# A change to a kernel

A Trainium2 kernel in raw Bass. Each change is traced through the code before it is run; then its result is given, and at the end why.

## The inputs

From the reference program:

~~~python
kernel_name = 'mk_flamingo_gated_d4_seqx_r4_97f1f4'
~~~

The reference program's inputs, by name, type and shape:

~~~text
x: float32 [2, 1024, 256]
ctx_1024: float32 [2, 77, 256]
mask_Bx1x1xS2_fk0: float32 [2, 1, 1, 77]
mask_BxS2_bf1: bool [2, 77]
mask_BxS2_bk0: bool [2, 77]
g_xattn: float32 [4]
g_ffn: float32 [4]
L0_xattn_Wq: float32 [256, 256]
L0_xattn_bq: float32 [256]
L0_xattn_Wk: float32 [256, 256]
L0_xattn_bk: float32 [256]
L0_xattn_Wv: float32 [256, 256]
L0_xattn_bv: float32 [256]
L0_xattn_Wo: float32 [256, 256]
L0_xattn_bo: float32 [256]
L0_ffn_routing_token: float32 [256]
L0_ffn_light_gamma: float32 [256]
L0_ffn_light_w1: float32 [256, 128]
L0_ffn_light_b1: float32 [128]
L0_ffn_light_w2: float32 [128, 256]
L0_ffn_light_b2: float32 [256]
L0_ffn_heavy_gamma: float32 [256]
L0_ffn_heavy_w1: float32 [256, 1024]
L0_ffn_heavy_b1: float32 [1024]
L0_ffn_heavy_w2: float32 [1024, 256]
L0_ffn_heavy_b2: float32 [256]
L1_xattn_g_x: float32 [256]
L1_xattn_b_x: float32 [256]
L1_xattn_g_l: float32 [256]
L1_xattn_b_l: float32 [256]
L1_xattn_Wq: float32 [256, 1024]
L1_xattn_Wkv: float32 [256, 2048]
L1_xattn_Wout: float32 [1024, 256]
L1_xattn_g_o: float32 [256]
L1_xattn_b_o: float32 [256]
L1_ffn_w1: float32 [1024, 256]
L1_ffn_conv_w: float32 [1024, 1, 3]
L1_ffn_conv_b: float32 [1024]
L1_ffn_w2: float32 [256, 1024]
L2_xattn_Wq: float32 [256, 256]
L2_xattn_bq: float32 [256]
L2_xattn_Wk: float32 [256, 256]
L2_xattn_bk: float32 [256]
L2_xattn_Wv: float32 [256, 256]
L2_xattn_bv: float32 [256]
L2_xattn_Wo: float32 [256, 256]
L2_xattn_bo: float32 [256]
L2_ffn_wg: float32 [8, 256]
L2_ffn_bg: float32 [8]
L2_ffn_Wgate: float32 [8, 1024, 256]
L2_ffn_Wup: float32 [8, 1024, 256]
L2_ffn_Wdown: float32 [8, 256, 1024]
L3_xattn_ln_x_g: float32 [256]
L3_xattn_ln_x_b: float32 [256]
L3_xattn_ln_l_g: float32 [256]
L3_xattn_ln_l_b: float32 [256]
L3_xattn_q_gamma: float32 [64]
L3_xattn_k_gamma: float32 [64]
L3_xattn_W_q: float32 [256, 256]
L3_xattn_W_kv: float32 [256, 512]
L3_xattn_W_out: float32 [256, 256]
L3_xattn_b_out: float32 [256]
L3_ffn_ln1_w: float32 [256]
L3_ffn_ln1_b: float32 [256]
L3_ffn_w_qkv: float32 [256, 768]
L3_ffn_w_proj: float32 [256, 256]
L3_ffn_ln2_w: float32 [256]
L3_ffn_ln2_b: float32 [256]
L3_ffn_gate_w: float32 [256, 8]
L3_ffn_gate_b: float32 [8]
L3_ffn_w1: float32 [8, 256, 1024]
L3_ffn_w2: float32 [8, 1024, 256]
~~~

## The kernel

This version passes the check below. Parts that the changes do not touch are left out, as marked.

~~~python
from contextlib import ExitStack
import concourse.bass as bass
from concourse import mybir
import numpy as np
P = 128
B, S, D = 2, 1024, 256
TOK = B * S
KD = D // P
NT = S // P
TT = TOK // P
CH = 512
NC = TOK // CH
CT = CH // P
SC = 77
# ... lines 15 to 29 left out
    def add(self, ins):
        self.n += 1
        ins.then_inc(self.sem, 1)
    def wait(self, passed=None):
        if passed is None:
            self.eng.wait_ge(self.sem, self.base + self.n)
        else:
            pause(self.eng, self.sem, self.base + self.n, passed)
# ... lines 38 to 46 left out
class Consts:
    def __init__(self, nc):
        self.nc, self.taken = nc, []
    def semaphore(self, name):
        self.taken.append(self.nc.alloc_semaphore(name))
# ... lines 52 to 60 left out
def setup(nc, ctx, io):
    c = Consts(nc)
    def sb(name, shape, dt=F32):
        return ctx.enter_context(nc.sbuf_tensor(name, shape, dt))
# ... lines 65 to 75 left out
    io["slots_in"] = nc.dram_tensor("slots_in", (slot_tiles(2) * SLOTS, D), F32, kind="Internal").ap()
    io["slots_out"] = nc.dram_tensor("slots_out", (slot_tiles(2) * SLOTS, D), F32, kind="Internal").ap()
# ... lines 78 to 107 left out
def norm_stats(nc, dve, step, x, stats, mv, n, parts=P):
# ... lines 109 to 113 left out
def norm_apply(nc, dve, step, out, x, mv, rstd, std, n, parts=P):
# ... lines 115 to 120 left out
def plan16(n_kt, cross):
    units, look = 16, 2 if cross else 1
    paces = (2,) if cross else (2, 3, 3, 2, 2, 2, 2, 0)
    if cross:
        jobs = {(0, 0): [("q", 0, 2)], (2, 0): [("q", 0, 3)], (3, 0): [("xt", 1, 0)], (4, 0): [("xt", 1, 1), ("q", 1, 0)], (6, 0): [("q", 1, 1)],
                (8, 0): [("q", 1, 2), ("wo", 0, 0)], (9, 0): [("wo", 0, 1)], (10, 0): [("q", 1, 3)], (15, 0): [("wo", 1, 0)]}
        norm_at = 2
    else:
        jobs = {(5, 1): [("xt", 1, 0)], (5, 3): [("xt", 1, 1)], (5, 5): [("v", 1, 0)], (6, 1): [("v", 1, 1)], (6, 3): [("q", 1, 0)], (6, 5): [("k", 1, 0)],
# ... lines 130 to 135 left out
    events, slot, ring = [], 0, 0
    def job(kind, *at):
        nonlocal slot
        events.append((kind, slot, *at))
        slot += 1
    def maxima(u, steps):
        nonlocal ring
        for k in steps:
            events.append(("max", ring, u, k))
            ring += 2
# ... lines 146 to 197 left out
    at = {(e[2], e[3]): e[1] for e in events if e[0] == "scores"}
    return [(e[0], at[e[2], e[3]], e[2], e[3]) if e[0] == "values" else e for e in events]
def attention16(nc, c, name, x_in, x_out, w, gate, ctx_t=None, mask=None, ln=None, twice=False, slots=None):
    QUADS, RING, PROBS = 4, 3, 3
# ... lines 202 to 210 left out
    with ExitStack() as ctx:
        def sb(n, shape, dt=F32):
            return ctx.enter_context(nc.sbuf_tensor(f"{name}_{n}", shape, dt))
        slot_ps = ctx.enter_context(nc.psum_tensor(f"{name}_slot", [P, 4, 512], F32))
        ring = ctx.enter_context(nc.psum_tensor(f"{name}_ring", [P, RING, 512], F32))
# ... lines 216 to 226 left out
        Q, Qb = sb("Q", [P, QUADS, S]), sb("Qb", [P, QUADS, S], BF16)
        K, Kb = sb("K", [P, QUADS, nk]), sb("Kb", [P, QUADS, nk], BF16)
# ... lines 229 to 271 left out
        def _(pool):
# ... lines 273 to 285 left out
            if slots is not None:
                pool.dma_start(slots.rearrange("(n p) d -> p n d", p=P),
                               c.zeros[:].unsqueeze(1).broadcast_to([P, slots.shape[0] // P, D])).then_inc(c.cleared, 16)
# ... lines 289 to 292 left out
            for e in plan:
                if e[0] in ("q", "k"):
                    low_terms(*e)
                if e[0] == "kc":
                    pool.wait_ge(s["slot_done"], e[1] + 1)
                    pool.tensor_copy(Kb[:], K[:]).then_inc(s["low_ready"], 1)
# ... lines 299 to 305 left out
        def _(pe):
# ... lines 307 to 354 left out
            def maxima(r, u, k):
                b, q, h = parts_of(u)
                free_banks(r, 2)
                if k == 0:
                    pe.wait_ge(s["low_ready"], max(low_at["q", b, q], low_at["kc" if cross else ("k", b, q)]))
                for t in (range(4) if cross else [k // 4]):
                    at = h * CH + t * P
                    for e in range(2):
                        j = 2 * (k % 2 if cross else k // 2 % 2) + e
                        rows = slice(32 * j, 32 * j + 32)
                        bank = ring[:, (r + e) % RING, :]
                        out, keys = (bank[:, t * P:t * P + SC], slice(b * SC, b * SC + SC)) if cross else (bank, slice(k % 2 * CH, k % 2 * CH + CH))
                        last = nc.tensor.matmul(out, Qb[rows, q, at:at + P], Kb[rows, q, keys], start=True, stop=True, tile_position=(32 * j, 0))
                last.then_inc(s["max_psum"], 1)
# ... lines 369 to 374 left out
            def scores(m, u, i):
# ... lines 376 to 380 left out
                at = b * SC if cross else i * P
                for j in range(4):
                    rows = slice(32 * j, 32 * j + 32)
                    last = nc.tensor.matmul(slot_ps[0:kw, (m + j // 2) % 2 * 2 + j % 2, :], K[rows, q, at:at + kw], Q[rows, q, h * CH:(h + 1) * CH],
# ... lines 385 to 408 left out
            for e in plan:
# ... lines 410 to 419 left out
                elif e[0] == "max":
                    maxima(*e[1:])
# ... lines 422 to 430 left out
        def _(act):
            def deviations(b):
                act.wait_ge(s["var_ready"], b * rounds + 1)
                nc.scalar.activation(std[:, b, :], mv[:, b, :, 1], ACT.Sqrt, bias=c.eps[:, 0:1]).then_inc(s["std_ready"], 1)
                if twice:
                    act.wait_ge(s["var_ready"], b * rounds + 2)
                    nc.scalar.activation(std2[:, b, :], var2[:, b, :], ACT.Sqrt, bias=c.eps[:, 0:1]).then_inc(s["std_ready"], 1)
            def context_keys(m):
                act.wait_ge(s["slot_ready"], m + 1)
                for q in range(QUADS):
                    ins = nc.scalar.activation(K[:, q, :], slot_ps[:, q // 3, q % 3 * nk:q % 3 * nk + nk], ACT.Identity, bias=bqk[:, 4 + q:5 + q])
                ins.then_inc(s["slot_done"], 1)
            def context_values(m):
                act.wait_ge(s["slot_ready"], m + 1)
                nc.scalar.activation(V[0:SC, :, 0, :], slot_ps[0:SC, m % 2 * 2:m % 2 * 2 + 2, :], ACT.Copy).then_inc(s["slot_done"], 1)
            def turn_x(m, b, k):
# ... lines 447 to 449 left out
                else:
                    ins = nc.scalar.activation(xT[:, k, :], s2[m % 2], ACT.Copy)
                ins.then_inc(s["slot_done"], 1)
            def project(kind, m, b, q):
                act.wait_ge(s["slot_ready"], m + 1)
                if kind == "q":
                    ins = nc.scalar.activation(Q[:, q, :], s2[m % 2], ACT.Identity, bias=bqk[:, q:q + 1], scale=0.25)
                else:
                    ins = nc.scalar.activation(K[:, q, :], s2[m % 2], ACT.Identity, bias=bqk[:, 4 + q:5 + q])
                ins.then_inc(s["slot_done"], 1)
            def project_values(m, b, half):
                act.wait_ge(s["slot_ready"], m + 1)
                nc.scalar.activation(V[:, b, 4 * half:4 * half + 4, :].rearrange("p t (h d) -> p (t h) d", d=32)[:, :, 0:16],
                                     s2[m % 2].rearrange("p (h d) -> p h d", d=16), ACT.Copy).then_inc(s["slot_done"], 1)
# ... lines 464 to 470 left out
            def keep_sums(u):
# ... lines 472 to 474 left out
                nc.scalar.activation(raw[u % 2][:], pv[:], ACT.Copy).then_inc(s["raw_ready"], 1)
            def project_out(m, b, half):
# ... lines 477 to 479 left out
                if gate is None:
                    ins = nc.scalar.activation(res[:], s2[m % 2], ACT.Copy)
                else:
                    ins = nc.scalar.activation(res[:], s2[m % 2], ACT.Copy, scale=c.gates[:, gate:gate + 1])
# ... lines 484 to 515 left out
        def _(dve):
            step, div = Tally(dve, s["norm_step"]), Tally(dve, s["div_step"])
            def statistics(b):
# ... lines 519 to 528 left out
                step.add(nc.vector.reciprocal(rstd[:, b, :], std[:, b, :]))
                step.wait()
                if twice:
# ... lines 532 to 535 left out
                    step.add(nc.vector.reciprocal(rstd2[:, b, :], std2[:, b, :]))
# ... lines 537 to 548 left out
            def maxima(r, u, k, seen):
                dve.wait_ge(s["max_psum"], seen)
                for e in range(2):
                    bank = ring[:, (r + e) % RING, :]
                    if cross:
                        j = 2 * (k % 2) + e
                        ins = nc.vector.tensor_reduce(W[:, u % W_BUFS, :, 32 * j + 16:32 * j + 17], bank.rearrange("p (t n) -> p t n", t=4)[:, :, 0:SC],
                                                      AX.X, ALU.max)
                    else:
                        col = k // 4 * 4 + 2 * (k // 2 % 2) + e
                        ins = nc.vector.tensor_reduce(halves[:, k % 2, col:col + 1], bank, AX.X, ALU.max)
                    ins.then_inc(s["ring_done"], 1)
            def turn(r, u):
# ... lines 562 to 571 left out
                at = slice(h * CH, (h + 1) * CH)
                nc.vector.scalar_tensor_tensor(Q[:, q, at], ring[:, r % RING, :], -1.0, Q[:, q, at], ALU.mult, ALU.add).then_inc(s["shifted"], 1)
                dve.wait_ge(s["shifted"], u + 1)
                dve.sem_inc(s["ring_done"], 1)
            def divide(u):
# ... lines 577 to 583 left out
                div.add(nc.vector.reciprocal(inv[:], turned[:].rearrange("p (c r) -> p c r", r=32)[:, :, 16]))
                div.wait()
                div.add(nc.vector.transpose(rsum[:], inv[:].unsqueeze(2).broadcast_to([P, CH // 32, 32])))
# ... lines 587 to 595 left out
            for e in plan:
# ... lines 597 to 606 left out
                elif e[0] == "max":
                    seen += 1
                    maxima(*e[1:], seen)
                elif e[0] == "turn":
                    turn(*e[1:])
                elif e[0] == "divide":
                    divide(e[1])
                elif e[0] == "wo":
# ... lines 615 to 623 stand in the diff
        nonlocal slot
        events.append((kind, slot, *at))
        slot += 1
    def maxima(n):
        nonlocal ring, n_max, n_turn
        for at, k, after in waiting[:n]:
            events.append(("max", ring, at, k, n_max))
            ring, n_max = ring + 2, n_max + 1
            if after is not None:
                events.append(("tops", n_turn, at, *after))
                ready.append((n_turn, at, *after))
                n_turn += 1
        del waiting[:n]
    def turn(n):
        for at in ready[:n]:
            job("turn", *at)
        del ready[:n]
    def sums(at, h):
        nonlocal ring
        events.append(("sums", ring, at, h))
        ring += 1
    def steps(at, ts, after):
        ks = [k for t in ts for k in (2 * t, 2 * t + 1)] + [2 * NT + t // 4 for t in ts[::4]]
        return [(at, k, after if k == ks[-1] else None) for k in ks]
    def close(at, h):
        if at % pairs == pairs - 1:
            events.append(("close", None, at // pairs * 2 + h))
    events += [("cnorm", None), ("norm", None, 0)]
    job("cx")
    events.append(("norm", None, 1))
    job("xt", 0)
# ... lines 655 to 661 stand in the diff
    maxima(8)
    turn(1)
    for at in range(phases):
        more = at + 1 < phases
# ... lines 666 to 681 stand in the diff
                    if h and left > 0:
                        maxima(1)
                        left -= 1
                else:
                    for kt in (2 * g - 2, 2 * g - 1):
                        events.append(("value", None, at, h, kt))
                    if left > 0:
                        maxima(1)
# ... lines 690 to 702 stand in the diff
                    if left > 0:
                        maxima(1)
                        left -= 1
                if at == 0 and g == 4:
                    job("xt", 2 + h)
                if at == 0 and g == 2:
                    events.append(("norm", None, 2 + h))
                if g == 2 and 1 <= at <= 2:
                    events.append(("bias", None, 2 * at - 2 + h))
        assert not waiting and not ready
    end = (phases - 1, 1)
    events.append(("value", None, *end, NT))
    sums(*end)
    job("wo", *end)
    close(*end)
    return events
def cross64(nc, c, name, x_in, x_out, w_qkv, w_o, gate, ctx_in, mask, mask_t, ln, rms=None, out_ln=None, out_b=None):
    PAIRS = w_qkv.shape[0]
    U = B * PAIRS
    n_keys = S + SC
    KT = NT + 1
# ... lines 724 to 726 left out
    CW = 96
    plan = plan64(PAIRS, rms is not None)
    jobs = [e for e in plan if e[0] in ("cx", "xt", "q", "k", "c", "qs", "ks", "cs", "v")]
    projected = {e[0:1] + e[2:]: n + 1 for n, e in enumerate(jobs)}
    slot_of = {e[0:1] + e[2:]: e[1] for e in jobs}
# ... lines 732 to 735 left out
    with ExitStack() as ctx:
        def sb(n, shape, dt=F32):
            return ctx.enter_context(nc.sbuf_tensor(f"{name}_{n}", shape, dt))
        x, lT = sb("x", [P, TT, D]), sb("lT", [P, KD, TOK])
        slots = ctx.enter_context(nc.psum_tensor(f"{name}_slots", [P, 4, 512], F32))
        ring = ctx.enter_context(nc.psum_tensor(f"{name}_ring", [P, RING, 512], F32))
# ... lines 742 to 744 left out
        cx = sb("cx", [SC, B, D])
# ... lines 746 to 748 left out
        power = sb("power", [P, S // 32])
        cstats, cmv, csize = sb("cstats", [SC, B, 6]), sb("cmv", [SC, B, 2]), sb("csize", [SC, B])
        cT = sb("cT", [P, KD, B * SC])
# ... lines 752 to 754 left out
        Q, K = [sb(f"Q{i}", [P, S]) for i in range(2)], [sb(f"K{i}", [P, KT * P]) for i in range(2)]
        V = [sb(f"V{i}", [P, KT, P]) for i in range(2)]
        Qb, Kb = [sb(f"Qb{i}", [P, S], BF16) for i in range(2)], [sb(f"Kb{i}", [P, n_keys], BF16) for i in range(2)]
# ... lines 758 to 766 left out
        mask_in, mask_col = sb("mask_in", [1, B * SC], U8), sb("mask_col", [SC, B], U8)
        mrow, mcol = sb("mrow", [P, B, 4, SC], BF16), sb("mcol", [P, B])
        ob = sb("ob", [P, D])
        rest = [(wo, w_o), (ob, row_tile(out_b if out_ln is None else out_ln[1], P))]
        if out_ln is not None:
            og = sb("og", [P, D])
            ostats, omv = sb("ostats", [P, CT, 6]), sb("omv", [P, CT, 2])
            osize, olean = sb("osize", [P, CT]), sb("olean", [P, CT])
            rest.append((og, row_tile(out_ln[0], P)))
# ... lines 776 to 782 stand in the diff
                 "cvar_ready csize_ready var_ready size_ready pool_step xn_ready proj_done slot_done0 slot_done1 q_ready k_ready kc_ready qb_ready kb_ready kcb_ready "
                 "max_psum ring_done top_ready turn_step w_ready turn_psum score_psum value_done pool_added raw_ready sums_ready div_step root_turned root_ready root_step "
                 "wo_psum acc_ready close_step ovar_ready olean_ready acc_normed bias_added scaled stored dve_step")
        s = {n: c.semaphore(f"{name}_{n}") for n in names.split()}
        x_loaded, out_ready = [[c.semaphore(f"{name}_{n}{i}") for i in range(NC)] for n in ("x_loaded", "out_ready")]
# ... lines 788 to 800 left out
        def _(sp):
# ... lines 802 to 806 left out
            sp.dma_start(cx[:], ctx_in.rearrange("(b p) d -> p b d", p=SC)).then_inc(s["c_loaded"], 16)
# ... lines 808 to 810 left out
            sp.dma_start(mask_in[:], mask.rearrange("b n -> (b n)").unsqueeze(0)).then_inc(s["mask_loaded"], 16)
# ... lines 812 to 825 left out
        def _(pool):
            for i in range(2):
                pool.memset(V[i][:, NT, :], 0.0).then_inc(s["rows_set"], 1)
                pool.memset(K[i][:, n_keys:], 0.0).then_inc(s["rows_set"], 1)
# ... lines 830 to 832 left out
            if rms is not None:
                pool.memset(sq[2][:], 0.0).then_inc(s["rows_set"], 1)
            step = Tally(pool, s["pool_step"])
            step.add(pool.memset(power[:], -0.5))
            step.wait()
            if rms is not None:
                pool.wait_ge(s["rest_loaded"], n_rest)
                step.add(pool.tensor_scalar(gam[:, 0:1], gam[:, 0:1], 0.125, None, ALU.mult))
# ... lines 841 to 843 left out
                return pool.tensor_scalar(to, to, -1.0, None, ALU.mult)
            def norm(n):
                pool.wait_ge(s["var_ready"], n + 1)
                step.add(pool.tensor_scalar(size[:, n, :], mv[:, n, :, 1], 1.0 + EPS, EPS * EPS, ALU.mult, ALU.add))
                step.wait()
# ... lines 849 to 860 stand in the diff
                if out_ln is not None:
                    pool.tensor_scalar(og[:], og[:], c.gates[:, gate:gate + 1], None, ALU.mult).then_inc(s["gates_ready"], 1)
            def add_bias(n):
                pool.wait_ge(s["gates_ready"], 2 if out_ln is not None else 1)
                pool.wait_ge(s["xn_ready"], n + 1)
                chunk = x[:, n * CT:(n + 1) * CT, :]
                pool.tensor_tensor(chunk, chunk, ob[:].unsqueeze(1).broadcast_to([P, CT, D]), ALU.add).then_inc(s["bias_added"], 1)
            def close(n):
# ... lines 869 to 872 left out
                step.add(pool.tensor_tensor(osize[:], osize[:], power[:, 0:CT], ALU.pow))
# ... lines 874 to 878 left out
                pool.tensor_tensor(part, part, og[:].unsqueeze(1).broadcast_to([P, CT, D]), ALU.mult).then_inc(s["scaled"], 1)
# ... lines 880 to 882 left out
            for e in plan:
# ... lines 884 to 887 left out
                elif e[0] == "cnorm":
                    pool.wait_ge(s["cvar_ready"], 1)
                    step.add(pool.tensor_scalar(csize[:], cmv[:, :, 1], EPS, None, ALU.add))
                    step.wait()
# ... lines 892 to 899 stand in the diff
                    m, at, h, kt = e[1:]
                    n = item(at, h, kt)
                    g = 2 * at + h
                    if kt == 1:
# ... lines 904 to 914 left out
        def _(pe):
            pe.wait_ge(s["rows_set"], rows_total)
            def turn_context(m):
                out = slot_free(pe, m)
                pe.wait_ge(s["cx_ready"], 1)
                for k in range(KD):
                    for b in range(B):
                        last = nc.tensor.transpose(out[:, k * CH + b * P:k * CH + b * P + SC], cx[:, b, k * P:(k + 1) * P], c.ident[0:SC, 0:SC])
# ... lines 923 to 930 left out
            def project(kind, m, at):
# ... lines 932 to 943 left out
                elif kind in ("qs", "ks", "cs"):
                    j = "qkc".index(kind[0])
                    slot_used(pe, slot_of[kind[0], at])
                    for cols in ([slice(0, CW)] if kind == "cs" else [slice(0, HALF), slice(HALF, S)]):
                        last = nc.tensor.matmul(out[:, cols], c.half64[:], sq[j][:, cols], start=True, stop=True)
                elif kind == "c":
                    if at == 0:
                        slot_used(pe, slot_of["cx",])
                    here = slice(b * SC, (b + 1) * SC)
                    for k in range(KD):
                        nc.tensor.matmul(out[:, 0:SC], wi[:, 1, k, :], cT[:, k, here], start=k == 0, stop=k == KD - 1)
                    for k in range(KD):
                        last = nc.tensor.matmul(out[0:SC, CH:CH + P], cT[:, k, here], wi[:, 2, k, :], start=k == 0, stop=k == KD - 1)
# ... lines 957 to 962 left out
            def max_step(u, at, k, seen):
                t, h = divmod(k, 2)
                i = at % 2
                if k == 0:
                    if rms is None:
                        for kind in ("q", "k"):
                            slot_used(pe, slot_of[kind, at])
                    else:
                        for n in ("qb_ready", "kb_ready"):
                            pe.wait_ge(s[n], at + 1)
                if t == NT:
                    pe.wait_ge(s["kcb_ready"], at + 1)
# ... lines 975 to 978 left out
                if t < NT:
                    for e in range(2):
                        d = slice(64 * e, 64 * e + 64)
                        last = nc.tensor.matmul(ring[:, (u + e) % RING, :], Qb[i][d, t * P:(t + 1) * P], Kb[i][d, h * CH:(h + 1) * CH],
                                                start=True, stop=True, tile_position=(64 * e, 0))
                else:
                    for e in range(2):
                        d = slice(64 * e, 64 * e + 64)
                        out = ring[:, (u + e) % RING, :].rearrange("p (t n) -> p t n", t=4)[:, :, 0:SC]
                        nc.tensor.matmul(out, ones_b[d, :], mrow[d, at // PAIRS, :, :], start=True, stop=False, tile_position=(64 * e, 0))
                    for n in range(4):
                        for e in range(2):
                            d = slice(64 * e, 64 * e + 64)
                            last = nc.tensor.matmul(ring[:, (u + e) % RING, n * P:n * P + SC], Qb[i][d, (4 * h + n) * P:(4 * h + n + 1) * P],
                                                    Kb[i][d, S:n_keys], start=False, stop=n == 3, tile_position=(64 * e, 0))
                last.then_inc(s["max_psum"], 1)
            def turn(m, n, lo, hi):
                out = slot_free(pe, m)
                pe.wait_ge(s["w_ready"], n + 1)
                for t in range(lo, hi):
# ... lines 999 to 1002 left out
            def score(m, at, h, kt):
                i = at % 2
                if h == 0 and kt == 0:
                    for n in ("q_ready", "k_ready"):
                        pe.wait_ge(s[n], at + 1)
                if h == 0 and kt == NT:
                    pe.wait_ge(s["kc_ready"], at + 1)
                out = slot_free(pe, m)
                for e in range(2):
                    d = slice(64 * e, 64 * e + 64)
                    nc.tensor.matmul(out[:, e * HALF:(e + 1) * HALF], K[i][d, kt * P:(kt + 1) * P], Q[i][d, h * HALF:(h + 1) * HALF],
# ... lines 1014 to 1017 left out
                for e in range(2):
                    d = slice(64 * e, 64 * e + 64)
# ... lines 1020 to 1050 left out
            for e in plan:
# ... lines 1052 to 1057 left out
                elif e[0] == "turn":
                    m, n, at, lo, hi = e[1:]
                    turn(m, n, lo, hi)
# ... lines 1061 to 1068 left out
                elif e[0] in ("q", "k", "c", "qs", "ks", "cs", "v"):
                    project(*e)
        @block.scalar
        def _(act):
# ... lines 1073 to 1080 left out
            def keep_context(m):
                act.wait_ge(s["ln_loaded"], 16)
                act.wait_ge(s["proj_done"], projected["cx",])
                for k in range(KD):
                    for b in range(B):
                        ins = nc.scalar.activation(cT[:, k, b * SC:(b + 1) * SC], s2[m % 2][:, k * CH + b * P:k * CH + b * P + SC], ACT.Identity,
# ... lines 1087 to 1094 left out
            def evacuate(kind, m, at):
                ps, i = s2[m % 2], at % 2
                act.wait_ge(s["proj_done"], projected[kind, at])
                if rms is not None and kind in ("q", "k", "c"):
                    j = "qkc".index(kind)
                    cols = slice(0, SC) if kind == "c" else slice(0, S)
                    nc.scalar.activation(raw_in[j][:, cols], ps[:, cols], ACT.Copy)
                    ins = nc.scalar.activation(sq[j][:, cols], ps[:, cols], ACT.Square, scale=0.125)
                    if kind == "c":
                        ins = nc.scalar.activation(V[i][0:SC, NT, :], ps[0:SC, CH:CH + P], ACT.Copy)
                elif kind == "q":
                    nc.scalar.activation(Q[i][:], ps, ACT.Copy, scale=0.125).then_inc(s["q_ready"], 1)
                    ins = nc.scalar.activation(Qb[i][:], ps, ACT.Copy, scale=0.125)
                elif kind == "k":
                    nc.scalar.activation(K[i][:, 0:S], ps, ACT.Copy).then_inc(s["k_ready"], 1)
                    ins = nc.scalar.activation(Kb[i][:, 0:S], ps, ACT.Copy)
                elif kind == "c":
                    nc.scalar.activation(K[i][:, S:n_keys], ps[:, 0:SC], ACT.Copy).then_inc(s["kc_ready"], 1)
                    nc.scalar.activation(Kb[i][:, S:n_keys], ps[:, 0:SC], ACT.Copy).then_inc(s["kcb_ready"], 1)
                    ins = nc.scalar.activation(V[i][0:SC, NT, :], ps[0:SC, CH:CH + P], ACT.Copy)
# ... lines 1115 to 1131 stand in the diff
                    part = acc[:, n * CT + t, :]
                    ins = nc.scalar.activation(part, part, ACT.Identity, scale=osize[:, t:t + 1], bias=olean[:, t:t + 1])
                ins.then_inc(s["acc_normed"], 1)
            def exponentials(m, at, h, kt):
# ... lines 1136 to 1149 left out
            for e in plan:
                if e[0] == "score":
                    exponentials(*e[1:])
                elif e[0] == "turn":
                    m, n, at, lo, hi = e[1:]
                    cols = slice(lo * P, hi * P)
                    act.wait_ge(s["turn_psum"], n + 1)
                    nc.scalar.activation(shift[at % 2][:, cols], s2[m % 2][:, cols], ACT.Copy).then_inc(slot_done[m % 2], 1)
                elif e[0] == "norm":
                    normalise(e[2])
                elif e[0] == "cx":
                    keep_context(e[1])
                elif e[0] == "xt":
                    keep_x(*e[1:])
# ... lines 1164 to 1170 stand in the diff
        def _(dve):
            step, turn_step, div = Tally(dve, s["dve_step"]), Tally(dve, s["turn_step"]), Tally(dve, s["div_step"])
            root_step, closing = Tally(dve, s["root_step"]), Tally(dve, s["close_step"])
            step.add(nc.vector.memset(mcol[:], -1e30))
# ... lines 1175 to 1188 left out
            def masks():
                dve.wait_ge(s["mask_loaded"], 32)
                step.wait()
                for e in range(2):
                    ins = nc.vector.tensor_scalar(mrow[64 * e:64 * e + 1], mask_in[:].rearrange("p (b n) -> p b n", b=B).unsqueeze(2).broadcast_to([1, B, 4, SC]),
                                                  1e30, -1e30, ALU.mult, ALU.add)
                ins.then_inc(s["mrow_ready"], 1)
                nc.vector.tensor_scalar(mcol[0:SC, :], mask_col[:], 1e30, -1e30, ALU.mult, ALU.add).then_inc(s["mrow_ready"], 1)
# ... lines 1197 to 1205 left out
                ins.then_inc(s["var_ready"], 1)
            def turn_roots(kind, m, at):
                j = ("qs", "ks", "cs").index(kind)
                dve.wait_ge(s["proj_done"], projected[kind, at])
# ... lines 1210 to 1223 stand in the diff
                    dve.wait_ge(s["top_ready"], len([e for e in turns if e[2] < at]))
                dve.wait_ge(s["max_psum"], seen + 1)
                for e in range(2):
                    bank = ring[:, (u + e) % RING, :]
                    if t < NT:
                        ins = nc.vector.tensor_reduce(tops[:, e * NT + t, h:h + 1], bank, AX.X, ALU.max)
                    else:
                        ins = nc.vector.tensor_reduce(tops[:, e * NT + 4 * h:e * NT + 4 * h + 4, 2:3],
                                                      bank.rearrange("p (t n) -> p t n", t=4)[:, :, 0:SC], AX.X, ALU.max)
                    ins.then_inc(s["ring_done"], 1)
            def turn(n, at, lo, hi, used):
                tiles = [a.rearrange("p (e t) k -> p e t k", e=2)[:, :, lo:hi, :] for a in (tops[:], W[:])]
                high = top[:].rearrange("p (e t) -> p e t", e=2)[:, :, lo:hi]
# ... lines 1237 to 1250 left out
            def divide(u, at, h):
# ... lines 1252 to 1258 left out
                div.add(nc.vector.reciprocal(inv[:], turned[:].rearrange("p (c r) -> p c r", r=32)[:, :, 0]))
                div.wait()
                div.add(nc.vector.transpose(bank, inv[:].unsqueeze(2).broadcast_to([P, HALF // 32, 32])))
# ... lines 1262 to 1275 left out
            def close(n, m):
# ... lines 1277 to 1290 left out
                if n == NC - 1:
                    dve.wait_ge(s["gates_ready"], 2)
                    dve.wait_ge(s["acc_normed"], n + 1)
                    nc.vector.tensor_tensor(part, part, og[:].unsqueeze(1).broadcast_to([P, CT, D]), ALU.mult).then_inc(s["scaled"], 1)
# ... lines 1295 to 1299 left out
            for e in plan:
# ... lines 1301 to 1303 left out
                    norm(e[2])
                    if e[2] == 1:
                        masks()
                elif e[0] == "cx":
                    apply_context()
# ... lines 1309 to 1315 stand in the diff
                elif e[0] == "tops":
                    turn(*e[1:], used)
                elif e[0] == "value" and e[4] == NT:
                    keep_raw(e[2], e[3])
                elif e[0] == "sums":
# ... lines 1321 to 1326 left out
def normed(nc, ctx, c, name, x_in, mode="plain", ln=None, outs=(), token=None, keep_xn=False):
    keep = Kept()
    def sb(n, shape, dt=F32):
        return ctx.enter_context(nc.sbuf_tensor(f"{name}_{n}", shape, dt))
    keep.x = x = sb("x", [P, TT, D])
    with ExitStack() as inner:
        def tmp(n, shape, dt=F32):
# ... lines 1334 to 1336 left out
        if mode == "rms":
# ... lines 1338 to 1365 left out
        def _(dve):
            step = Tally(dve, s["step"])
            for n in range(NC):
                ts = range(n * CT, (n + 1) * CT)
                cols = slice(n * CT, (n + 1) * CT)
# ... lines 1371 to 1378 left out
                step.add(nc.vector.reciprocal(rstd[:, cols], std[:, cols]))
# ... lines 1380 to 1389 left out
                if mode == "twice":
# ... lines 1391 to 1397 left out
                    step.add(nc.vector.reciprocal(rstd[:, cols], scale[:, cols]))
# ... lines 1399 to 1403 left out
                if mode == "rms":
# ... lines 1405 to 1417 left out
                    step.add(nc.vector.reciprocal(scale[:, cols], scale[:, cols]))
# ... lines 1419 to 1423 left out
                else:
# ... lines 1425 to 1429 left out
                    step.add(nc.vector.reciprocal(scale[:, cols], size[:, cols]))
# ... lines 1431 to 1448 left out
        def _(act):
            if n_cst:
                act.wait_ge(s["cst_loaded"], 16 * n_cst)
            def root(n):
                cols = slice(n * CT, (n + 1) * CT)
                act.wait_ge(s["var_ready"], n + 1)
                nc.scalar.activation(std[:, cols], mv[:, cols, 1], ACT.Sqrt, bias=c.eps[:, 0:1]).then_inc(s["std_ready"], 1)
                if mode == "twice":
                    act.wait_ge(s["sq_ready"], n + 1)
                    nc.scalar.activation(scale[:, cols], mv[:, cols, 1], ACT.Sqrt, bias=c.eps[:, 0:1]).then_inc(s["len_ready"], 1)
                if mode == "rms":
                    act.wait_ge(s["sq_ready"], n + 1)
                    nc.scalar.activation(scale[:, cols], size[:, cols], ACT.Sqrt).then_inc(s["len_ready"], 1)
            root(0)
            for n in range(NC):
                if n + 1 < NC:
                    root(n + 1)
                act.wait_ge(s["turned_ready"], n + 1)
                for i, (dst, off) in enumerate(outs):
                    for k in range(KD):
                        d = dst[:, k, n * CH:(n + 1) * CH]
                        if ln is None:
                            nc.scalar.activation(d, turned[:, n, k, :], ACT.Copy)
                        elif off:
                            nc.scalar.activation(d, turned[:, n, k, :], ACT.Identity, scale=lnw[:, k, 0:1], bias=lnw[:, k, 1:2])
                        else:
                            nc.scalar.activation(d, turned[:, n, k, :], ACT.Copy, scale=lnw[:, k, i:i + 1])
    return keep
def route_tokens(nc, ctx, c, name, route, scratch):
    n_iter, k_eff = 50, min(256 * 9.0 / 8.0, S)
    log_k = float(np.log(np.float32(k_eff)))
    def keep(n, shape, dt=F32):
        return ctx.enter_context(nc.sbuf_tensor(f"{name}_{n}", shape, dt))
    t_col, t_all = keep("t_col", [P, P]), keep("t_all", [P, TOK])
    e_col, before = keep("e_col", [P, TT]), keep("before", [P, 2 * S])
    with ExitStack() as inner:
        def tmp(n, shape, dt=F32):
# ... lines 1486 to 1499 left out
        def wide(v):
            return v[:].unsqueeze(2).broadcast_to([P, B, NT])
# ... lines 1502 to 1535 left out
        def _(dve):
# ... lines 1537 to 1543 left out
            with dve.Fori(0, n_iter - 1) as i:
                dve.wait_ge(s["na_ready"], i + 1)
                nc.vector.tensor_tensor(sbm[:], r3, wide(na), ALU.min).then_inc(s["loop_step"], 1)
                nc.vector.tensor_tensor(top[:], best_all[:], na[:], ALU.min).then_inc(s["loop_step"], 1)
                dve.wait_ge(s["loop_step"], i * 2 + 2)
                nc.vector.tensor_tensor(sbm[:], sbm[:], wide(top), ALU.subtract).then_inc(s["sbm_ready"], 1)
# ... lines 1550 to 1556 left out
            tail.add(nc.vector.tensor_tensor(t3, r3, wide(na), ALU.subtract))
# ... lines 1558 to 1564 left out
    t_col, t_all, e_col, before = scores
# ... lines 1566 to 1582 left out
def ffn0(nc, c, name, x_in, x_out, gate, io):
    DH = io["l0_w1h"].shape[1]
    MH = DH // P
    with ExitStack() as ctx:
        def sb(n, shape, dt=F32):
            return ctx.enter_context(nc.sbuf_tensor(f"{name}_{n}", shape, dt))
# ... lines 1589 to 1652 left out
        def _(dve):
# ... lines 1654 to 1656 left out
            with dve.Fori(0, NC) as n:
# ... lines 1658 to 1662 left out
                nc.vector.tensor_tensor(yh[:], out_h[:], b2h[:].unsqueeze(1).broadcast_to([P, CT, D]), ALU.add).then_inc(s["out_free"], 1)
# ... lines 1664 to 1673 left out
def ffn1(nc, c, name, x_in, x_out, gate, io):
    DH = io["l1_w1"].shape[1]
    MH = DH // P
    with ExitStack() as ctx:
        def sb(n, shape, dt=F32):
            return ctx.enter_context(nc.sbuf_tensor(f"{name}_{n}", shape, dt))
# ... lines 1680 to 1750 left out
        def _(act):
            act.wait_ge(s["row_ps"], 1)
            act.wait_ge(s["tern_ready"], 2)
            nc.scalar.activation(row[:].rearrange("p b n -> p (b n)"), outf, ACT.Copy, scale=mean[:, 0:1]).then_inc(s["row_ready"], 1)
# ... lines 1755 to 1846 left out
def moe(nc, c, name, x_in, x_out, gate, top, io, w, ln=None, base=None):
# ... lines 1848 to 1858 left out
    with ExitStack() as ctx:
        def sb(n, shape, dt=F32):
            return ctx.enter_context(nc.sbuf_tensor(f"{name}_{n}", shape, dt))
# ... lines 1862 to 1877 left out
        at, at_row = sb("at", [P, top, TT]), sb("at_row", [P, top, TT], U32)
# ... lines 1879 to 1907 left out
        def _(sp):
# ... lines 1909 to 1912 left out
            def load(first, i):
                sp.dma_start(xg[i][:], slots_in[bass.ds(first, SLOTS), :].rearrange("(t p) d -> p t d", p=P)).then_inc(s[f"xg_loaded{i}"], 16)
            def store(first, i):
                sp.dma_start(slots_out[bass.ds(first, SLOTS), :].rearrange("(t p) d -> p t d", p=P), y[i][:]).then_inc(s[f"y_stored{i}"], 16)
# ... lines 1917 to 2047 left out
        def _(dve):
# ... lines 2049 to 2070 left out
            if top > 1:
                nc.vector.tensor_tensor(wt[:], lg[:], lead[:].unsqueeze(2).broadcast_to([P, TT, E]), ALU.subtract).then_inc(s["shift_ready"], 1)
# ... lines 2073 to 2187 left out
def kernel(**inputs):
# ... lines 2189 to 2195 left out
    for n, v in arrays.items():
        v = np.ascontiguousarray(v)
        feed[f"in_{n}"] = v
        io[n] = nc.dram_tensor(f"in_{n}", v.shape, mybir.dt.from_np(v.dtype), kind="ExternalInput").ap()
    io["out"] = nc.dram_tensor("out_0", (TOK, D), F32, kind="ExternalOutput").ap()
    for i in range(8):
        io[f"x{i}"] = nc.dram_tensor(f"x_{i}", (TOK, D), F32, kind="Internal").ap()
# ... lines 2203 to 2207 left out
def program(nc, io):
    with ExitStack() as ctx:
        c = setup(nc, ctx, io)
        io["scratch"] = nc.dram_tensor("scratch", (TT, P), F32, kind="Internal").ap()
# ... lines 2212 to 2225 left out
        cross64(nc, c, "l3x", io["x5"], io["x6"], io["l3_qkv"], io["l3_wo"], 3, io["ctx"], io["mask3"], io["mask3_t"], io["l3_ln"],
                    rms=io["l3_gam"], out_b=io["l3_bo"])
# ... lines 2228 to 2280 left out
~~~

## The check

Each version is built for the chip and then run in the instruction-level simulator with its race detector on. The run must end, and the outputs must be finite and agree with the reference within bounds. A version can fail by a data race, a semaphore race, a deadlock, NaN or inf, wrong values, a read of memory that it has not written, or a refusal by the build. The simulator fills memory that was never written with NaN and refuses most reads of bytes that still belong to an earlier tile.

## Change 1, to the kernel above

~~~diff
--- before.py
+++ after.py
@@ -615,9 +615,9 @@
                     add_residual(*e[1:])
 def plan64(pairs, rms):
     phases = B * pairs
-    jobs = {0: ["q", "k", "c"], 1: ["qs", "ks", "cs"] if rms else [], 2: ["v"]}
-    first = 2 if rms else 1
-    caps = ((4, 2, 2 if rms else 4, 4, 2), (3, 2, 3, 4, 0) if rms else (2, 2, 3, 2, 0))
+    jobs = {(0, 0): ["q", "k"], (0, 1): ["c", "qs", "ks", "cs"]} if rms else {(0, 0): ["q"], (0, 1): ["c"], (1, 0): ["k"]}
+    jobs[2, 1] = ["v"]
+    caps = ((4, 2, 4, 4, 2), (3, 2, 3, 4, 0) if rms else (2, 2, 3, 2, 0))
     events, slot, ring, n_max, n_turn = [], 0, 0, 0, 0
     waiting, ready = [], []
     def job(kind, *at):
@@ -655,7 +655,8 @@
     job("xt", 1)
     for kind in ("q", "k", "c") + (("qs", "ks", "cs") if rms else ()):
         job(kind, 0)
-    events += [("root", None, kind, 0) for kind in ("qs", "ks", "cs") if rms]
+    if rms:
+        events += [("root", None, 0), ("low", None, 0)]
     waiting += steps(0, range(0, 4), (0, 4)) + steps(0, range(4, NT), (4, NT))
     maxima(4)
     job("v", 0)
@@ -666,16 +667,25 @@
         for h in range(2):
             last = (at, 0) if h else (at - 1, 1)
             for g in range(5):
-                if h == 0 and g == first and more:
+                if h == 0 and g == 2 and more:
                     waiting += steps(at + 1, range(NT), (0, NT))
                 left, due = caps[h][g], len(ready)
                 for kt in range(2 * g, min(2 * g + 2, NT + 1)):
                     events.append(("score", slot, at, h, kt))
                     slot += 1
-                    maxima(min(left, 1))
-                    left -= 1
+                    if not (rms and h == 0 and g == 2):
+                        maxima(min(left, 1))
+                        left -= 1
                 if g == 1 and last[0] >= 0:
                     sums(*last)
+                if rms and h == 0 and g == 2 and more:
+                    events.append(("low", None, at + 1))
+                if h == 0 and more:
+                    for kind in jobs.get((g, 0), ()):
+                        job(kind, at + 1)
+                        if g == 0 and left > 0:
+                            maxima(1)
+                            left -= 1
                 if g == 0:
                     if last[0] >= 0:
                         events.append(("value", None, *last, NT))
@@ -690,13 +700,13 @@
                         left -= 1
                 turn(due)
                 if h == 0 and more:
-                    for kind in jobs.get(g, ()):
+                    if g == 1 and rms:
+                        events.append(("root", None, at + 1))
+                    for kind in jobs.get((g, 1), ()):
                         job(kind, at + 1)
-                        if left > 0 and kind != "c":
+                        if left > 0:
                             maxima(1)
                             left -= 1
-                    if g == 1 and rms:
-                        events += [("root", None, kind, at + 1) for kind in jobs[1]]
                 if g == 3 and last[0] >= 0:
                     job("wo", *last)
                     close(*last)
@@ -776,7 +786,8 @@
         if rms is not None:
             gam = sb("gam", [P, 2])
             raw_in, sq = [[sb(f"{n}{j}", [P, wide]) for j, wide in enumerate((S, S, CW))] for n in ("raw_in", "sq")]
-            root = [sb(f"root{j}", [P, wide // 32]) for j, wide in enumerate((S, S, CW))]
+            root = sb("root", [P, (2 * S + CW) // 32])
+            root_at = [slice(0, S // 32), slice(S // 32, 2 * S // 32), slice(2 * S // 32, (2 * S + CW) // 32)]
             rest.append((gam, rms))
         n_rest, rows_total = 16 * len(rest), 8 if rms is not None else 7
         names = ("c_loaded ln_loaded rest_loaded mask_loaded rows_set mrow_ready gates_ready w_loaded0 w_loaded1 cx_ready "
@@ -849,12 +860,6 @@
                 step.add(pool.tensor_tensor(size[:, n, :], size[:, n, :], power[:, 0:CT], ALU.pow))
                 step.wait()
                 lean_out(lean[:, n, :], mv[:, n, :, 0], size[:, n, :]).then_inc(s["size_ready"], 1)
-            def roots(kind, at):
-                j = ("qs", "ks", "cs").index(kind)
-                pool.wait_ge(s["root_turned"], 3 * at + j + 1)
-                step.add(pool.tensor_scalar(root[j][:], sq[j][:].rearrange("p (c r) -> p c r", r=32)[:, :, 0], 1e-16, None, ALU.max))
-                step.wait()
-                pool.tensor_tensor(root[j][:], root[j][:], power[:, 0:root[j].shape[1]], ALU.pow).then_inc(s["root_ready"], 1)
             def set_gates():
                 pool.wait_ge(s["rest_loaded"], n_rest)
                 pool.tensor_scalar(ob[:], ob[:], c.gates[:, gate:gate + 1], None, ALU.mult).then_inc(s["gates_ready"], 1)
@@ -892,8 +897,6 @@
                     pool.tensor_tensor(csize[:], csize[:], power[0:SC, 0:B], ALU.pow).then_inc(s["csize_ready"], 1)
                 elif e[0] == "norm":
                     norm(e[2])
-                elif e[0] == "root":
-                    roots(e[2], e[3])
                 elif e == ("score", slot_of[0, 0, 0], 0, 0, 0):
                     set_gates()
                 elif e[0] == "score" and e[4] > 0:
@@ -1115,17 +1118,19 @@
                 else:
                     ins = nc.scalar.activation(V[i][:, 0:NT, :].rearrange("p t d -> p (t d)"), ps, ACT.Copy)
                 ins.then_inc(slot_done[m % 2], 1)
-            def keep_low(kind, at):
+            def roots(at):
+                act.wait_ge(s["root_turned"], 3 * at + 3)
+                for j in range(3):
+                    ins = nc.scalar.activation(root[:, root_at[j]], sq[j][:].rearrange("p (c r) -> p c r", r=32)[:, :, 0], ACT.Sqrt)
+                ins.then_inc(s["root_ready"], 1)
+            def keep_low(at):
                 i = at % 2
-                if kind == "qs":
-                    act.wait_ge(s["q_ready"], at + 1)
-                    nc.scalar.activation(Qb[i][:], Q[i][:], ACT.Copy).then_inc(s["qb_ready"], 1)
-                elif kind == "ks":
-                    act.wait_ge(s["k_ready"], at + 1)
-                    nc.scalar.activation(Kb[i][:, 0:S], K[i][:, 0:S], ACT.Copy).then_inc(s["kb_ready"], 1)
-                else:
-                    act.wait_ge(s["kc_ready"], at + 1)
-                    nc.scalar.activation(Kb[i][:, S:n_keys], K[i][:, S:n_keys], ACT.Copy).then_inc(s["kcb_ready"], 1)
+                act.wait_ge(s["q_ready"], at + 1)
+                nc.scalar.activation(Qb[i][:], Q[i][:], ACT.Copy).then_inc(s["qb_ready"], 1)
+                act.wait_ge(s["k_ready"], at + 1)
+                nc.scalar.activation(Kb[i][:, 0:S], K[i][:, 0:S], ACT.Copy).then_inc(s["kb_ready"], 1)
+                act.wait_ge(s["kc_ready"], at + 1)
+                nc.scalar.activation(Kb[i][:, S:n_keys], K[i][:, S:n_keys], ACT.Copy).then_inc(s["kcb_ready"], 1)
             def close(n):
                 act.wait_ge(s["olean_ready"], n + 1)
                 for t in range(CT):
@@ -1164,7 +1169,9 @@
                 elif e[0] in ("q", "k", "c", "v"):
                     evacuate(*e)
                 elif e[0] == "root":
-                    keep_low(e[2], e[3])
+                    roots(e[2])
+                elif e[0] == "low":
+                    keep_low(e[2])
                 elif e[0] == "close" and out_ln is not None:
                     close(e[2])
         @block.vector
@@ -1210,14 +1217,20 @@
                 nc.vector.transpose(sq[j][:], s2[m % 2][:, 0:sq[j].shape[1]]).then_inc(slot_done[m % 2], 1)
                 slot_used(dve, m)
                 dve.sem_inc(s["root_turned"], 1)
-            def roots(kind, at):
-                j, i = ("qs", "ks", "cs").index(kind), at % 2
-                lo, n = (S, SC) if kind == "cs" else (0, S)
-                dve.wait_ge(s["root_ready"], 3 * at + j + 1)
-                root_step.add(nc.vector.transpose(sq[j][:], root[j][:].unsqueeze(2).broadcast_to([P, root[j].shape[1], 32])))
+            def roots(at):
+                i = at % 2
+                dve.wait_ge(s["root_ready"], at + 1)
+                root_step.add(nc.vector.tensor_scalar(root[:], root[:], 1e-8, None, ALU.max))
                 root_step.wait()
-                nc.vector.scalar_tensor_tensor((Q if kind == "qs" else K)[i][:, lo:lo + n], raw_in[j][:, 0:n], gam[:, min(j, 1):min(j, 1) + 1], sq[j][:, 0:n],
-                                               ALU.mult, ALU.mult).then_inc(s[("q_ready", "k_ready", "kc_ready")[j]], 1)
+                root_step.add(nc.vector.reciprocal(root[:], root[:]))
+                root_step.wait()
+                for j in range(3):
+                    lo, n = (S, SC) if j == 2 else (0, S)
+                    wide = sq[j].shape[1] // 32
+                    root_step.add(nc.vector.transpose(sq[j][:], root[:, root_at[j]].unsqueeze(2).broadcast_to([P, wide, 32])))
+                    root_step.wait()
+                    nc.vector.scalar_tensor_tensor((K if j else Q)[i][:, lo:lo + n], raw_in[j][:, 0:n], gam[:, min(j, 1):min(j, 1) + 1], sq[j][:, 0:n],
+                                                   ALU.mult, ALU.mult).then_inc(s[("q_ready", "k_ready", "kc_ready")[j]], 1)
             def max_step(u, at, k, seen):
                 t, h = divmod(k, 2)
                 if k == 0 and at:
@@ -1309,7 +1322,7 @@
                 elif e[0] in ("qs", "ks", "cs"):
                     turn_roots(*e)
                 elif e[0] == "root":
-                    roots(e[2], e[3])
+                    roots(e[2])
                 elif e[0] == "max":
                     used = e[1] + 2
                     max_step(*e[1:])
~~~

### Trace

1. Hunks in order.
- `jobs`, `caps`: jobs are keyed by (g, side), and `first` goes. For rms, q,k sit at (0,0) and c,qs,ks,cs at (0,1). Without rms, q is at (0,0), c at (0,1), k at (1,0). v is at (2,1), and the cap at h=0, g=2 is 4.
- Opening events: one `root` and one `low` for phase 0.
- Group loop: refill of `waiting` at g == 2, no maxima beside the g=2 scores for rms, `low` at g=2, jobs ahead of the values.
- Second job place: `root` at g=1, and c may now draw a maximum.
- `root`: one tensor [P, 67] with three slices.
- Pool: `roots` and its dispatch go.
- ACT: `roots(at)` with Sqrt, and a `keep_low(at)` that does all three copies.
- ACT and DVE dispatch; DVE `roots(at)` with max, reciprocal, then three transposes and multiplies.

2. Do all maxima fit before `assert not waiting and not ready`? `steps(at+1, range(NT), ...)` gives 16 + 2 = 18.
- rms, at=0, h=0: g2 gives one after the values and one after v (2). g3 gives two scores and one values (5). At g3 `last[0]` is -1, so no wo. g4 has one score and one values (7).
- h=1: g0 gives 3 (10), g1 gives 2 (12), g2 gives 3 (15). g3 gives two scores and one values (18). `due` at g3 is 0 and at g4 is 1, so `turn(due)` empties `ready`.
- Middle phase: wo at h=0, g3 adds one, so 8 after h=0, 16 after h=1, g2, and 18 in g3.
- Last phase: `more` is false and nothing is added.
- Without rms, at=0: 4+3+2 = 9, then 2+2+3+2 gives 18, turned in g4.

The assert holds.

3. Phase 0's own 18 steps: `maxima(4)` and `maxima(8)` leave 6. rms g0 takes two with scores and two with q and k; g1 takes two. Without rms, g0 takes two scores, one q, one c, and g1 two. The second turn has `due` 1 at g2, before the h=1 scores need tiles 4 to 7. The refill at g2 therefore finds `waiting` empty.

4. Can PE meet a maximum of at+1 before its bf16 operands can exist? `max_step` with k == 0 waits `pe.wait_ge(s[n], at + 1)` on `qb_ready` and `kb_ready`. The first such event stands after g=2's values, while `low` is appended before them, thanks to `if not (rms and h == 0 and g == 2)`. In the opening, `low` precedes `maxima(4)`. `low` waits on `q_ready`, `k_ready` and `kc_ready`, raised by DVE at `root` in g=1. `root` on DVE waits on ACT at the same event, and ACT waits `root_turned` >= 3*at+3, raised by qs, ks, cs in g=0. Every such edge points backward in the plan, so no cycle forms among the printed waits.

5. Counts: `root_ready` now rises once per phase, on the last of three Sqrt instructions, and DVE waits at+1: 1, 2, and so on. The Trainium skill's TensorE page calls ACT strict FIFO, so the last increment covers the two Sqrts before it. `root_turned` reaches 3 after phase 0 and 6 after phase 1, and each `sem_inc` follows `slot_used(dve, m)`. All counts agree.

6. Shapes: (2*1024+96)/32 = 67, with slices 0:32, 32:64, 64:67. Reading column 0 of each block of 32 in `sq[j]` gives 32, 32 and 3 columns, matching. The broadcast transpose reads [P, 32, 32] or [P, 3, 32] into 1024 or 96 columns. All operands are fp32 in SBUF, so no PSUM rule is touched. Every column of `root` is written before the DVE max reads it.

7. Arithmetic: the old form was max(s, 1e-16)^-0.5, and the new one is 1/max(sqrt(s), 1e-8), the same function with the same floor. Sqrt receives sums of squares. Could columns 77 to 95 of `sq[2]` go bad? They are 0 in phase 0, giving 1e8 after the reciprocal. The next sum is about 1e10 at most, its root about 1e5: positive and finite. The multiply uses only `sq[j][:, 0:n]` with n = 77.

8. DVE against itself: the skill's VectorE page warns that DRAIN does not make a same-engine read after write safe. Max, reciprocal and each transpose are each followed by `root_step.wait()` before their reader. The multiply of j and the transpose of j+1 touch different `sq` tensors.

9. Does evacuation of q for at+1 overwrite `raw_in` and `sq` while DVE multiplies for at? ACT passed `keep_low(at)` earlier, where `act.wait_ge(s["kc_ready"], at + 1)` and its two siblings cover all three multiplies. The same waits cover `root`: its last reader, the third transpose, finished before the third multiply.

10. `Q[i]`, `K[i]` rewritten for at+1 were read by scores of at-1. DVE's root follows `proj_done` of cs(at+1), behind those scores in PE order, and the TensorE page says matmuls complete in program order. ACT's own earlier reads in `keep_low(at-1)` precede its `root_ready`. `Qb` and `Kb` rewritten in `low` follow the same chain, past the maxima of at-1.

11. `V[i][0:SC, NT, :]` is the delicate one: value(at-1, 1, NT) is issued in phase at, g=0. If c stood at (0,0), its evacuation could strike first. The key is `(0, 1): ["c", ...]` for rms and `(0, 1): ["c"]` otherwise, after that value, and ACT waits `projected[kind, at]`. V's main tiles come at (2,1), later still.

12. The removed Pool block also ordered something: Pool scales `gam[:, 0:1]` with `step.add`, and the old `root_ready` came after `step.wait()`. DVE now gets `root_ready` from ACT. Who orders the scaling? In `cnorm`, Pool runs `step.wait()`, whose tally includes the gam step, before the increment of `csize_ready`. The context apply needs csize, and `pe.wait_ge(s["cx_ready"], 1)` precedes cT, hence c, cs and root. The wait inside `apply_context` is left out, but csize has no other producer. `rest_loaded` was waited on before the scaling, so the load is covered too.

13. `projected` and `slot_of` are recomputed from the plan, so the moved jobs get matching numbers. v remains the last weight user of each phase; the line that reloads weights is left out. Pool's `set_gates` branch is untouched, and the `power` columns it still uses remain written.

14. Weighing: plan counts close at 18, waits point backward, and the new buffer is wholly written and guarded. The riskiest new access is DVE's read of `gam` without Pool's `root_ready`; the `cnorm` `step.wait()` before `csize_ready` closes it. Next is V's row under c, closed by the (0,1) key. The forecast is a pass, with remaining doubt in left-out engine loops.

Verdict before the run: it passes the check (chance of passing: 85 in 100).

### Result

The version passed the check. It also gave the right result on a Trainium2 chip.

## Why change 1 passed

A near version deadlocked:

~~~text
DeadlockException: Deadlock detected!
simulate(): machine quiescent with 18 timeline(s) still parked — deadlock:
  core 0 I-14876: parked on SemWait { wait: SyncWait { sync_type: semaphore, id: 117, ant_name: Some("l3x_proj_done"), wait_mode: sem_ge_imm, wait_value: Some(17), wait_reg: None }, receive_overhead_ns: 0 }
  core 0 I-14938: parked on SemWait { wait: SyncWait { sync_type: semaphore, id: 113, ant_name: Some("l3x_var_ready"), wait_mode: sem_ge_imm, wait_value: Some(3), wait_reg: None }, receive_overhead_ns: 35 }
[cut]
~~~

From that version to this one:

~~~diff
--- before.py
+++ after.py
@@ -679,4 +679,6 @@
                 if g == 1 and last[0] >= 0:
                     sums(*last)
+                if rms and h == 0 and g == 2 and more:
+                    events.append(("low", None, at + 1))
                 if h == 0 and more:
                     for kind in jobs.get((g, 0), ()):
@@ -701,6 +703,4 @@
                     if g == 1 and rms:
                         events.append(("root", None, at + 1))
-                    if g == 2 and rms:
-                        events.append(("low", None, at + 1))
                     for kind in jobs.get((g, 1), ()):
                         job(kind, at + 1)
~~~

The delicate place is phase 0, h = 0, g = 2. There `waiting` is refilled with the next phase's maxima, and PE's first of them (k == 0) waits for `qb_ready` and `kb_ready`, which ACT raises only in `keep_low`. The passing version appends `("low", None, at + 1)` before any of those maxima: the score places are barred by `if not (rms and h == 0 and g == 2)`, and the first draw comes after the values.

The near version appended `low` after `turn(due)`. In its plan order a maximum is drawn after the values, then a turn (due is 1), then `low`. PE parks in the maximum. ACT must first pass `act.wait_ge(s["turn_psum"], n + 1)`, whose matmuls PE has not reached, and `low` stands behind it.

The message fits. Jobs up to phase 1's v count 3 + 6 + 1 + 2 + 4 + 1 = 17, so v was never projected. The waiter of `l3x_proj_done` is not named; SP's weight reload is likely. `l3x_var_ready` 3 fits `norm(2)`, which DVE likely never reached behind the parked maximum. The rule comes from the code: PE, ACT, DVE and Pool each follow the plan in order, so a producer event must precede its consumer where anything its own engine waits for in between depends on the parked consumer.

The trace in hindsight. The forecast was right. Step 4 decided it: it placed `low` before the first next-phase maximum and credited the guard on the score places. It did not follow ACT's turn wait, the other half of the near version's cycle. The recounts hold: 18 steps a phase, 6 left after 12, 67 root columns. Step 12 leans on the unprinted body of `apply_context`. Step 5 takes completion order from a FIFO queue, an inference. Steps 4 and 14 leave the unprinted engine loops open. The pass settles these for the simulator, and the chip run gave the right result.

To carry over. When a plan walked in order by several engines is rearranged, check that each producing event precedes the first event that waits on it, and that no wait of the producer's own engine between the two depends on the parked consumer.
